# A change to a kernel

A Trainium2 kernel in raw Bass. Each change is traced through the code before it is run; then its result is given, and at the end why.

## The inputs

From the reference program:

~~~python
kernel_name = 'mk_gnn_resnorm_d2_gnn_r8_6b9563'
~~~

The reference program's inputs, by name, type and shape:

~~~text
x: float32 [6250, 96]
src: int32 [206250]
dst: int32 [206250]
edge_attr_4: float32 [206250, 4]
L0_gnn_W_node: float32 [96, 96]
L0_gnn_b_node: float32 [96]
L0_gnn_g_node: float32 [96]
L0_gnn_beta_node: float32 [96]
L0_gnn_W_edge: float32 [4, 96]
L0_gnn_b_edge: float32 [96]
L0_gnn_g_edge: float32 [96]
L0_gnn_beta_edge: float32 [96]
L0_gnn_W_msg: float32 [288, 96]
L0_gnn_b_msg: float32 [96]
L0_gnn_g_msg: float32 [96]
L0_gnn_beta_msg: float32 [96]
L1_gnn_W: float32 [3, 96, 96]
L1_gnn_att_src: float32 [3, 4, 24]
L1_gnn_att_dst: float32 [3, 4, 24]
L1_gnn_bias: float32 [3, 96]
~~~

## The kernel

This version passes the check below. Parts that the changes do not touch are left out, as marked.

~~~python
from contextlib import ExitStack
import concourse.bass as bass
from concourse import mybir
ALU = mybir.AluOpType
ACT = mybir.ActivationFunctionType
AX = mybir.AxisListType
F32 = mybir.dt.float32
I32 = mybir.dt.int32
BF16 = mybir.dt.bfloat16
P = 128
N, E, D, DE = 6250, 206250, 96, 4
LAYERS, H = 3, 4
C = D // H
EPS = 1e-5
SLOPE = 0.2
GAIN = 1 / SLOPE - 1
TPG = 7
GE = P * TPG
NG = -(-E // GE)
EPAD = NG * GE
NT = -(-N // P)
NPAD = NT * P
RING = 8
RING_M = 32
TOLD_M = 16
IDX_M = 4
CHUNK = 8
CHUNKS_A_GROUP = 13
NC = -(-NG // CHUNK)
IW = CHUNK * TPG
LAG = 4
LAG_M = 28
PACE_M = RING_M + RING_M // 8
WA = 32
NWA = NPAD // WA
SPARE_A = 2
TW = D + 1 + H
WX = TW + H
MW = D + 1
ROW_A = D + 4
TBW = WA + 4
PARTS = [(0, 0), (1, 0), (2, 0), (0, 1), (1, 1), (0, 2)]
KE = len(PARTS) * DE
KD = KE + 2
DIGIT = 7
QUADS_A = [[("row", -4), ("row", -3), ("row", -2), ("row", -1)],
           [("row", 0), ("row", 1), ("ready", 0), ("ready", 1)],
           [("table", 0), ("table", 1), ("slot", 0), ("slot", 1)],
           [("row", 0), ("row", 1), ("table", 0), ("table", 1)],
           [("table", -3), ("table", -2), None, None],
           [("slot", -3), ("slot", -2), None, None]]
QUADS_M = [[("ready", -1), ("ready", 0), ("ready", 1), ("slot_m", -1)],
           [("slot_m", 0), ("window", 0), ("window", 1), ("shift", 0)],
           [("shift", 1), ("node", -2), ("node", -1), None],
           [("edges", 2), ("edges", 3), ("node", 2), ("node", 3)],
           [("edges", 0), ("edges", 1), ("node", 0), ("node", 1)]]
LISTW = 64
AT_A, AT_M = 0, 4 * len(QUADS_A)
TOP = EPAD
BACK, STEPS_AT = 4, 8
PAIRS = NG * NWA // 2 + 2
LIST = -(-PAIRS // P) * P
CH = 512
FULL = E // CH
SPAN = 8
SURE = 4
KG = -(-NG // P)
MASKED = -1e30
# ... lines 69 to 75 stand in the diff
            return ctx.enter_context(nc.sbuf_tensor(name, shape, dt))
        def dram(name, shape, dt=F32):
            return nc.dram_tensor(name, shape, dt).ap()
        names = []
        def sem(name):
            names.append(name)
            return ctx.enter_context(nc.semaphore(name))
        table_m = dram("table_m", (NPAD, D))
        table_a = dram("table_a", (NPAD, TW))
        steps = dram("steps", (LIST, LISTW), I32)
        table_b = dram("table_b", (NPAD + WA, D))
        edge_parts = dram("edge_parts", (KD, EPAD), BF16)
        iota = sb("iota", [P, 2 * P])
        part = sb("part", [P, 1])
        part_i = sb("part_i", [P, 4], I32)
        ident = sb("ident", [P, P])
        ones = sb("ones", [P, P])
        dstf = sb("dstf", [P, (NG + 1) * TPG])
        ctl = sb("ctl", [1, 8], I32)
        ends = sb("ends", [1, NG], I32)
        select = sb("select", [P, WA, TBW])
        base_w = sb("base_w", [P, NWA + 1])
        pshift = sb("pshift", [P, WA])
        idx = sb("idx", [P, IDX_M, IW], I32)
        store = sb("store", [P, RING * TPG * TW + (NWA + SPARE_A) * ROW_A])
        rows = store[:, 0:RING * TPG * TW].rearrange("p (r j c) -> p r j c", r=RING, j=TPG)
        XT = sb("XT", [D + 1, NPAD + WA])
        xn = sb("xn", [P, NT, D])
        big = store[:, RING * TPG * TW:]
        w_all = sb("w_all", [D + 1, LAYERS, WX])
        bias_all = sb("bias_all", [D, LAYERS])
        w_l = sb("w_l", [D + 1, WX])
        bias_l = sb("bias_l", [D, 1])
        small = sb("small", [P, 64])
        rowsb = sb("rowsb", [P, 8, D])
        work = sb("work", [P, 8008])
        lnst = sb("lnst", [P, NT, 6])
        lnmv = sb("lnmv", [P, NT, 2])
        lnr = sb("lnr", [P, NT])
        ps = ctx.enter_context(nc.psum_tensor("ps", [P, 8, 512], F32))
        def bank(b, rows_, cols):
            return ps[0:rows_, b, 0:cols]
        s_e, s_dsti, s_we, s_cols, s_xw, s_late, s_ctl, s_xmem, s_xin = (
            sem(n) for n in ("s_e", "s_dsti", "s_we", "s_cols", "s_xw", "s_late", "s_ctl", "s_xmem", "s_xin"))
        s_iota = sem("s_iota")
        s_const = sem("s_const")
        s_v = sem("s_v")
        s_a = sem("s_a")
        s_p = sem("s_p")
        s_q = sem("s_q")
        wt = dict(
            Wn=sb("sWn", [D, D]), W1=sb("sW1", [D, D]), W2=sb("sW2", [D, D]), W3=sb("sW3", [D, D]),
 cols=sb("cols", [D, 8]),
            We6=sb("sWe6", [KE, D]), We_b=sb("sWe_b", [KE, D], BF16), We_dst=sb("sWe_dst", [KD, P], BF16),
            WT=sb("sWT", [D, LAYERS, D]), att=sb("att", [D, LAYERS, 2 * H]),
        )
        cols = wt["cols"]
        node_fix = sb("node_fix", [D + 1, D])
        sum_fix = sb("sum_fix", [D + 1, D])
        def split(dve, counted, v, parts):
            for k, p in enumerate(parts):
# ... lines 137 to 153 left out
        dst_c, dst_d = (store[:, 0:RING * TPG * TW][:, k * DSEG:(k + 1) * DSEG].bitcast(I32) for k in range(2))
# ... lines 155 to 158 left out
        lo_hi_i = sb("lohi", [P, 2 * KG], I32)
# ... lines 160 to 166 left out
        got_i = work[:, 6144 + LISTW:6144 + 2 * LISTW].bitcast(I32)
        FIELDS = ("q", "group", "base", "ready", "slot", "slot_m", "edges", "row", "table", "window", "shift", "node")
        of = {f: work[:, 5120 + 8 * k:5120 + 8 * k + STEPS_AT] for k, f in enumerate(FIELDS)}
        INTS = ("group", "ring", "ring_m", "base", "window", "table")
        int_of = {f: work[:, 5632 + 8 * k:5632 + 8 * k + STEPS_AT].bitcast(I32) for k, f in enumerate(INTS)}
# ... lines 172 to 179 left out
        lift = sb("lift", [D, P])
# ... lines 181 to 191 left out
        def load(eng, to, of, counted):
            eng.dma_start(to, of).then_inc(counted, 16)
        spare_w = work[0:KE, 1700:1700 + D]
        with nc.Block() as block:
            @block.sync
            def _(sp):
                dsti = work[:, 0:NG * TPG].bitcast(I32)
                load(sp, e_all, edge_view(edgeT), s_e)
                load(sp, dsti, dstg, s_dsti)
                load(sp, dst_c, dst.rearrange("(p n) -> p n", p=P), s_dst)
                with nc.allow_non_contiguous_dma(reason="columns of channels"):
                    for k in range(len(PARTS)):
                        load(sp, wt["We6"][k * DE:(k + 1) * DE, :], We, s_we)
                    for k, v in enumerate((bn, gn, betan, be, ge, betae, gm, betam)):
# ... lines 206 to 209 left out
                for e in range(3):
                    sp.wait_ge(s_split, 1 + 2 * e)
                    for k, (of_e, _) in enumerate(PARTS):
# ... lines 213 to 220 left out
                chunks = sp.value_load(ctl[0:1, 1:2], min_val=1, max_val=LIST // P)
                with sp.Fori(0, chunks) as c:
                    sp.wait_ge(s_rec, c + 1)
                    sp.dma_start(steps[bass.ds(c * P, P), :], got_i).then_inc(s_sent, 16)
# ... lines 225 to 228 left out
            def _(pool):
# ... lines 230 to 235 left out
            def _(act):
                load(act, XT[0:D, 0:NPAD], xT, s_xw)
                for k in range(2):
                    load(act, wt[f"W{k + 1}"][:], Wm[k * D:(k + 1) * D, :], s_xw)
                load(act, wt["Wn"][:], Wn, s_late)
                load(act, wt["W3"][:], Wm[2 * D:3 * D, :], s_late)
                with nc.allow_non_contiguous_dma(reason="columns of channels"):
# ... lines 243 to 265 left out
            def _(pe):
# ... lines 267 to 303 left out
                for b in range(NB):
# ... lines 305 to 307 left out
                    pe.matmul(bank(2 + b % 2, D, n), wt["Wn"][:], XT[0:D, b * 512:b * 512 + n],
                              start=True, stop=True).then_inc(s_n, 1)
            @block.vector
            def _(dve):
# ... lines 312 to 345 left out
                for k, (of_digit, by, op) in enumerate(zip(digits, (DIGIT, (1 << DIGIT) - 1), (ALU.arith_shift_right, ALU.bitwise_and))):
# ... lines 347 to 352 left out
                dve.tensor_copy(dstf[:, TPG:], work[:, 0:NG * TPG].bitcast(I32)).then_inc(s_const, 1)
# ... lines 354 to 402 left out
                dve.sem_inc(s_ctl, 1)
                link(dve.tensor_scalar(small[:, 26:27], part[:], 2.0, float(-BACK), ALU.mult, ALU.add))
                link(dve.tensor_scalar(of["q"], iota[:, 0:STEPS_AT], small[:, 26:27], None, ALU.add))
                link(dve.memset(got, 0.0))
                dve.wait_ge(s_we, 16 * len(PARTS))
                we = wt["We6"][:]
                for v in (1, 2):
                    lead = DE * min(k for k, (_, w) in enumerate(PARTS) if w == v)
                    link(dve.tensor_copy(wt["We_b"][:], we))
                    link(dve.tensor_scalar(small[0:KE, 2 + v:3 + v], part[0:KE, :], float(lead), None, ALU.is_ge))
                    link(dve.tensor_scalar(spare_w, wt["We_b"][:], small[0:KE, 2 + v:3 + v], None, ALU.mult))
                    link(dve.tensor_tensor(we, we, spare_w, ALU.subtract))
                dve.tensor_copy(wt["We_dst"][0:KE, 0:D], we)
                def over_groups(v):
                    return v.unsqueeze(2).broadcast_to([P, STEPS_AT, NG])
                def over_steps(v):
                    return v.unsqueeze(1).broadcast_to([P, STEPS_AT, NG])
                chunks = dve.value_load(ctl[0:1, 1:2], min_val=1, max_val=LIST // P)
                with dve.Fori(0, chunks) as c:
                    n = 0
                    def link(ins):
                        nonlocal n
                        n += 1
                        ins.then_inc(s_l, 1)
                        dve.wait_ge(s_l, OPS * c + n)
                    OPS = 15
                    link(dve.tensor_tensor(hit, over_steps(endv[:, 0, :]), over_groups(of["q"]), ALU.is_le))
                    link(dve.tensor_reduce(of["group"], hit, AX.X, ALU.add))
                    link(dve.tensor_tensor(hit, over_steps(iota[:, 0:NG]), over_groups(of["group"]), ALU.is_equal))
                    link(dve.tensor_tensor(hit, hit, over_steps(endv[:, 1, :]), ALU.mult))
                    link(dve.tensor_reduce(of["base"], hit, AX.X, ALU.add))
                    link(dve.scalar_tensor_tensor(of["base"], of["q"], float(WA), of["base"], ALU.mult, ALU.add))
                    dve.tensor_scalar(of["group"], of["group"], float(NG - 1), None, ALU.min)
                    link(dve.tensor_scalar(of["base"], of["base"], float(NPAD), 0.0, ALU.min, ALU.max))
                    dve.tensor_copy(int_of["group"], of["group"])
                    link(dve.tensor_copy(int_of["base"], of["base"]))
                    dve.tensor_scalar(int_of["ring"], int_of["group"], RING - 1, None, ALU.bitwise_and)
                    dve.tensor_scalar(int_of["ring_m"], int_of["group"], RING_M - 1, None, ALU.bitwise_and)
                    dve.tensor_scalar(int_of["window"], int_of["base"], 5, None, ALU.arith_shift_right)
                    link(dve.tensor_scalar(int_of["table"], int_of["base"], WA - 1, None, ALU.bitwise_and))
                    for f, of_int in (("window", "window"), ("table", "table"), ("shift", "table")):
                        dve.tensor_copy(of[f], int_of[of_int])
                    dve.tensor_copy(of["node"], of["base"])
                    dve.tensor_copy(of["slot_m"], int_of["ring_m"])
                    link(dve.tensor_copy(of["slot"], int_of["ring"]))
                    dve.tensor_scalar(of["edges"], of["group"], float(GE), None, ALU.mult)
                    dve.tensor_scalar(of["ready"], of["group"], 1.0, float(TPG), ALU.add, ALU.mult)
                    dve.tensor_scalar(of["row"], of["window"], float(ROW_A), None, ALU.mult)
                    link(dve.tensor_scalar(of["slot_m"], of["slot_m"], float(TPG * D), None, ALU.mult))
                    dve.tensor_scalar(of["slot"], of["slot"], float(TPG * TW), None, ALU.mult)
                    link(dve.tensor_scalar(of["table"], of["table"], float(TBW), None, ALU.mult))
                    for k, entry in enumerate(e for quad in (*QUADS_A, *QUADS_M) for e in quad):
                        if entry:
                            f, d = entry
                            last = dve.tensor_copy(got[:, k:k + 1], of[f][:, d + BACK:d + BACK + 1])
                    link(last)
                    link(dve.tensor_copy(got_i, got))
                    dve.sem_inc(s_rec, 1)
                    link(dve.tensor_scalar(of["q"], of["q"], float(2 * P), None, ALU.add))
                    assert n == OPS
                    dve.wait_ge(s_sent, 16 * c + 16)
                dve.wait_ge(s_w, 1)
                got_w = ps[0:D, 4, 256:256 + LAYERS * 2 * H].rearrange("p (l k h) -> p l k h", l=LAYERS, k=2)
# ... lines 466 to 472 stand in the diff
            eng.wait_ge(counted, register)
        sp_wanted, dve_wanted, pe_wanted = (e.alloc_register(f"wanted{k}") for k, e in enumerate((nc.sync, nc.vector, nc.tensor)))
        most = PAIRS - 2
        bounds = dict(row=(0, NWA * ROW_A), ready=(TPG, NG * TPG), window=(0, NWA), table=(0, (WA - 1) * TBW),
                      slot=(0, (RING - 1) * TPG * TW), slot_m=(0, (RING_M - 1) * TPG * D), edges=(0, EPAD - GE),
                      node=(0, NPAD), shift=(0, WA - 1))
        def listed(eng, quads, at_quads, wanted, i):
            k0, k1 = wanted[0], wanted[-1] + 1
            _, values = nc.values_load_multi_w_load_instructions(
                steps[bass.ds(i, 1), at_quads + 4 * k0:at_quads + 4 * k1], engines=[eng.engine], min_val=0, max_val=TOP,
                skip_runtime_bounds_check_because="the list is made of steps within these bounds")
            return {e: nc.s_assert_within(v, *bounds[e[0]], skip_runtime_bounds_check_because=
                                          "the list is made of steps within these bounds")
                    for e, v in zip(sum(quads[k0:k1], []), values) if e}
        def take_pairs(eng, quads, at_quads, wanted, step, last_apart=False):
            pairs = SURE + eng.value_load(ctl[0:1, 0:1], min_val=NG // 2 - SURE, max_val=most - SURE)
            def told_of(i):
                return listed(eng, quads, at_quads, wanted, i) if wanted else {}
            def pair(i, told, live):
                for par in (0, 1):
                    step(2 * i + par, par, lambda lag: live(par, lag), lambda f, lag: told[f, par - lag])
            ends_told = [told_of(pairs + k) for k in range(-1 if last_apart else 0, 2)]
            pair(0, told_of(0), lambda par, lag: lag <= par)
            pair(1, told_of(1), lambda par, lag: lag <= 2 + par)
            with eng.Fori(2, pairs - 1 if last_apart else pairs) as i:
                pair(i, told_of(i), lambda par, lag: True)
            if last_apart:
                pair(pairs - 1, ends_told[0], lambda par, lag: lag >= 0)
            pair(pairs, ends_told[-2], lambda par, lag: lag > par)
            pair(pairs + 1, ends_told[-1], lambda par, lag: lag > 2 + par)
        def release(sp, g):
            _, (end,) = nc.values_load_multi_w_load_instructions(
                ends[0:1, bass.ds(g, 1)], engines=[sp.engine], min_val=1, max_val=NG * (NWA + 1),
                skip_runtime_bounds_check_because="every group has one step or more, and no more than the windows")
            wait_positive(sp, shared["done"], end, sp_wanted)
            sp.sem_inc(shared["freed"], 1)
        def edge_block(quads, at_quads, table, width, emit, passes):
# ... lines 510 to 541 stand in the diff
                            release(sp, g - LAG)
                @block.gpsimd
                def _(pool):
                    def gather(g, k, c):
                        if k % CHUNK == 0:
                            pool.wait_ge(s_idx[k // CHUNK], c * 16 + 16)
                        if not (isinstance(g, int) and g < RING):
                            pool.wait_ge(freed, g - (RING - 1))
# ... lines 550 to 556 stand in the diff
                    for g in range(2 * CHUNK):
                        gather(g, g, 0)
                        if g == 1:
                            for v in emit.cleared_within:
                                pool.sem_clear(v)
                    with pool.Fori(1, NG // (2 * CHUNK)) as i:
                        for k in range(2 * CHUNK):
                            gather(i * (2 * CHUNK) + k, k, i)
                    for g in range(NG // (2 * CHUNK) * 2 * CHUNK, NG):
                        gather(g, g % (2 * CHUNK), g // (2 * CHUNK))
                @block.vector
                def _(dve):
                    take_pairs(dve, quads, at_quads, emit.vector_quads, emit.vector(dve))
                @block.scalar
                def _(act):
                    act.preload_act_table(ACT.Exp)
                    take_pairs(act, quads, at_quads, emit.scalar_quads, emit.scalar(act))
                @block.tensor
                def _(pe):
                    take_pairs(pe, quads, at_quads, emit.tensor_quads, emit.tensor(pe))
        TAIL = E - FULL * CH
        MACRO = FULL // SPAN
        REST = FULL - MACRO * SPAN
        e_in = work[0:KE, 0:SPAN * CH].bitcast(BF16).rearrange("p (b n) -> p b n", b=2)
        relu_u = work[0:D, 4704:4704 + 4 * CH].rearrange("p (b n) -> p b n", b=4)
        RING_END = RING_M * TPG * D
        estat = store[0:D, RING_END:RING_END + (FULL + 1) * 6].rearrange("p (n s) -> p n s", s=6)
        eq = work[:, 0:2 * TPG * WA].rearrange("p (s j n) -> p s j n", s=2, j=TPG)
        uT = work[:, 448:448 + 2 * GE].rearrange("p (s e) -> p s e", s=2)
        squares = work[:, 2240:2240 + TPG * D].rearrange("p (j c) -> p j c", j=TPG)
        square_sums = work[:, 2912:2912 + D]
        group_squares = work[:, 2912 + D:2912 + 2 * D]
        weights = work[:, 4096:4096 + 2 * D].rearrange("p (s c) -> p s c", s=2)
        bias_b = work[D:, 4288:4288 + D]
        vsum = work[:, 4704:4704 + TPG * D].rearrange("p (j c) -> p j c", j=TPG)
        rr = work[:, 5376:5376 + 2 * TPG * MW].rearrange("p (s j c) -> p s j c", s=2, j=TPG)
        edges_in = work[0:KD, 6752:6752 + GE].bitcast(BF16).rearrange("p (s e) -> p s e", s=2)
        b_in = work[D:, 7648:7648 + 2 * D].rearrange("p (s c) -> p s c", s=2)
        inside = small[:, 44:44 + 2 * TPG].rearrange("p (s j) -> p s j", s=2)
        selects = select[:].rearrange("p b k -> p (b k)")
        HALVES = [(0, 4), (4, TPG)]
        def rows_of(slot):
            return rows.rearrange("p r j c -> p (r j c)")[:, bass.ds(slot, TPG * TW)].rearrange("p (j c) -> p j c", c=TW)
        def message_rows(slot):
            return store[:, bass.ds(slot, TPG * D)].rearrange("p (j c) -> p j c", c=D)
        s_ein = [sem(f"s_ein{b}") for b in range(2)]
        s_u = sem("s_u")
        s_ru = sem("s_ru")
        s_st = sem("s_st")
        s_ew = sem("s_ew")
        s_sq = sem("s_sq")
        s_nodes = sem("s_nodes")
        s_nfix = sem("s_nfix")
        s_node = sem("s_node")
        s_node_added = sem("s_node_added")
        s_clear = sem("s_clear")
        s_weights_m = sem("s_weights_m")
        s_midx = [sem(f"s_midx{k}") for k in range(IDX_M)]
        s_edges = [sem(f"s_edges{k}") for k in range(2)]
        s_bin = [sem(f"s_bin{k}") for k in range(2)]
        m_sems = {n: sem(n) for n in (
            "eq_ready", "win_ready", "eqt_ready", "u_ready", "ut_ready", "pre_ready", "v_ready",
            "rr_ready", "s_ready", "inside_ready", "squares_ready", "squares_reduced", "squares_added")}
        NODE_BANKS = [4, 5, 6, 0, 1, 2, 3]
        lift_n = sb("lift_n", [D, D + 1])
        def node_bank(b):
            return NODE_BANKS[b % len(NODE_BANKS)]
        with nc.Block() as block:
            @block.sync
            def _(sp):
                def load_chunks(i, b):
                    if not (isinstance(i, int) and i == 0):
                        sp.wait_ge(s_u, 2 * SPAN * i - SPAN + SPAN * b)
                    sp.dma_start(e_in[:, b, :],
                                 edge_parts[0:KE, bass.ds(i * (2 * SPAN * CH) + b * SPAN * CH, SPAN * CH)]).then_inc(s_ein[b], 16)
                def load_indices(c, b):
                    sp.dma_start(idx[:, b, :], src[:, bass.ds(c * IW, IW)]).then_inc(s_midx[b], 16)
# ... lines 634 to 643 left out
                sp.dma_start(xn[0:N - (NT - 1) * P, NT - 1, :], x[(NT - 1) * P:N, :]).then_inc(s_xin, 16)
# ... lines 645 to 650 left out
                def hand_over(k, half_turns):
                    sp.wait_ge(shared[f"gat{k}"], half_turns * (16 * TPG) + 16 * TPG)
                    sp.sem_inc(shared["landed"], TPG)
                for g in range(LAG_M):
                    hand_over(g % TOLD_M, g // TOLD_M)
                    if g % CHUNK == CHUNK - 1:
                        load_indices(g // CHUNK + IDX_M, g // CHUNK)
                LOOPS = (NG - LAG_M - RING_M) // RING_M
                with sp.Fori(0, LOOPS) as i:
                    for u in range(RING_M):
                        k = LAG_M + u
                        hand_over(k % TOLD_M, i * (RING_M // TOLD_M) + k // TOLD_M)
                        if k % CHUNK == CHUNK - 1:
                            load_indices(i * IDX_M + k // CHUNK + IDX_M, k // CHUNK % IDX_M)
                        release(sp, i * RING_M + u)
                for g in range(LAG_M + LOOPS * RING_M, NG):
                    hand_over(g % TOLD_M, g // TOLD_M)
                    if g % CHUNK == CHUNK - 1 and g // CHUNK + IDX_M < NC:
                        load_indices(g // CHUNK + IDX_M, g // CHUNK % IDX_M)
# ... lines 670 to 672 left out
            def _(pool):
                def gather(g, k, turn):
                    if k % CHUNK == 0:
                        pool.wait_ge(s_midx[k // CHUNK], turn * 16 + 16)
                    if not (isinstance(turn, int) and turn == 0 and k < TOLD_M):
                        pool.wait_ge(shared[f"gat{k % TOLD_M}"], (turn * (RING_M // TOLD_M) + k // TOLD_M) * (16 * TPG))
                        pool.sem_inc(shared["paced"], 1)
                    for j in range(TPG):
                        at = k % CHUNK * TPG + j
                        pool.indirect_dma_start(store[:, (k * TPG + j) * D:(k * TPG + j + 1) * D], None, table_m,
                                                bass.IndirectOffsetOnAxis(ap=idx[:, k // CHUNK, at:at + 1], axis=0)).then_inc(shared[f"gat{k % TOLD_M}"], 16)
# ... lines 684 to 692 left out
                def gather_later(i, k):
                    pool.wait_ge(shared["freed"], i * RING_M + (k - (RING_M - 1)))
# ... lines 695 to 702 left out
            def _(pe):
# ... lines 704 to 745 left out
                def edge_product(q, par):
                    pe.wait_ge(s_edges[par], q * 8 + (16 - 8 * par))
                    if not (isinstance(q, int) and q < 2):
# ... lines 749 to 754 left out
                def message_product(k, par):
# ... lines 756 to 758 left out
                    if not (isinstance(k, int) and k == 0):
# ... lines 760 to 766 left out
                def node_sums(k, par):
                    pe.wait_ge(s["rr_ready"], k + 1)
                    if not (isinstance(k, int) and k < 2):
                        pe.wait_ge(shared["done"], k - 1)
# ... lines 771 to 782 left out
            def _(act):
# ... lines 784 to 807 left out
                def load_edges(par, column):
                    act.dma_start(edges_in[:, par, :], edge_parts[:, bass.ds(column, GE)]).then_inc(s_edges[par], 16)
                def load_b(par, node):
                    act.dma_start(b_in[:, par, :], table_b[bass.ds(node, WA), :]).then_inc(s_bin[par], 16)
                act.wait_ge(s_tab_b, 16 * 2)
                first = listed(act, QUADS_M, AT_M, (4,), 0)
                for par in range(2):
                    load_edges(par, first["edges", par])
                    load_b(par, first["node", par])
                def edge_relu(q, par):
                    act.wait_ge(s["u_ready"], q + 1)
                    if not (isinstance(q, int) and q < 2):
# ... lines 820 to 822 left out
                def message(k, par):
                    act.wait_ge(s["v_ready"], k + 1)
                    if not (isinstance(k, int) and k < 2):
                        act.wait_ge(s["s_ready"], k - 1)
                    nc.scalar.activation(rr[:, par, :, 0:D], vsum, ACT.Relu).then_inc(s["rr_ready"], 1)
                def square(k, par):
                    act.wait_ge(s["rr_ready"], k + 1)
                    act.wait_ge(s["inside_ready"], k + 1)
                    if not (isinstance(k, int) and k == 0):
# ... lines 832 to 835 left out
                def step(q, par, live, at):
                    if live(0):
                        edge_relu(q, par)
                    if live(-2):
                        load_edges(par, at("edges", -2))
# ... lines 841 to 848 left out
            def _(dve):
                s = m_sems
                dve.memset(xn[:, NT - 1, :], 0.0).then_inc(s_xmem, 1)
                for b in range(NB):
                    m = min(512, N - b * 512)
# ... lines 854 to 870 left out
                with dve.Fori(0, FULL // 4) as i:
                    for j in range(4):
                        dve.wait_ge(s_ru, 4 * i + j + 1)
                        dve.bn_stats(estat[:, bass.ds(4 * i + j, 1), :].rearrange("p n s -> p (n s)"), relu_u[:, j, :]).then_inc(s_st, 1)
# ... lines 875 to 904 left out
                def accumulate(k, par, at):
                    dve.wait_ge(s["s_ready"], k + 1)
                    if isinstance(k, int) and k == 0:
                        dve.wait_ge(s_clear, 1)
                    else:
                        dve.wait_ge(shared["done"], k)
                    sums = acc_m[:, bass.ds(at("node", 2), WA)]
                    dve.tensor_tensor(sums, sums, ps[0:MW, 6 + par, 0:WA], ALU.add).then_inc(shared["done"], 1)
                def add_squares(k, par):
                    dve.wait_ge(s["squares_ready"], k + 1)
                    if not (isinstance(k, int) and k == 0):
# ... lines 916 to 919 left out
                def match_turned(q, par, at):
                    dve.wait_ge(s["u_ready"], q + 1)
                    if not (isinstance(q, int) and q < 2):
                        dve.wait_ge(s["pre_ready"], 2 * q - 2)
                    dve.tensor_scalar(uT[D:, par].rearrange("p (b n) -> p b n", b=2), ps[D:, 2 * par:2 * par + 2, 0:GE // 2],
                                      base_w[D:, bass.ds(at("window", 0), 1)], pshift[D:, bass.ds(at("shift", 0), 1)],
# ... lines 926 to 928 left out
                def match(q, par, at):
                    d = dstf[:, bass.ds(at("ready", 0), TPG)]
                    dve.scalar_tensor_tensor(eq[:, par], d.unsqueeze(2).broadcast_to([P, TPG, WA]), base_w[:, bass.ds(at("window", 0), 1)],
                                             iota[:, bass.ds(at("shift", 0), WA)].unsqueeze(1).broadcast_to([P, TPG, WA]),
# ... lines 933 to 935 left out
                def add_source(k, par, at):
                    wait_positive(dve, shared["landed"], at("ready", 1), dve_wanted)
                    if not (isinstance(k, int) and k == 0):
# ... lines 939 to 967 left out
        folded = store[:, 0:RING * TPG * TW][:, 0:NT * D].rearrange("p (t c) -> p t c", c=D)
        rden = sb("rden", [P, NWA])
# ... lines 970 to 982 left out
        def pair_of(row, column):
            return big[:, bass.ds(row, 2 * ROW_A)].rearrange("p (k c) -> p k c", k=2)[:, :, column]
        class Attention:
            sems = shared
# ... lines 987 to 996 left out
            def vector(dve):
                s = a_sems
                def accumulate(k, par, at):
                    dve.wait_ge(s["parted"], k + 1)
                    for v in range(2):
                        a = big[:, bass.ds(at("row", 4) + v * ROW_A, D + 1)]
                        last = dve.scalar_tensor_tensor(a, a, keep[:, par, v:v + 1], part_sums[:, par, v, :], ALU.mult, ALU.add)
                    last.then_inc(shared["done"], 1)
                def maximum(k, par, at):
                    dve.wait_ge(s["positive_ready"], k + 1)
                    dve.sem_inc(s["turned"], 1)
# ... lines 1008 to 1011 left out
                def mismatch(q, par, at):
                    wait_positive(dve, shared["landed"], at("ready", 0), dve_wanted)
                    if isinstance(q, int) and q == 1:
                        dve.wait_ge(s["a_ready"], 1)
                    d = dstf[:, bass.ds(at("ready", 0), TPG)].unsqueeze(2).broadcast_to([P, TPG, WA])
                    dve.scalar_tensor_tensor(ne, d, big[:, bass.ds(at("row", 0) + BASE, 1)],
                                             selects[:, bass.ds(at("table", 0), WA)].unsqueeze(1).broadcast_to([P, TPG, WA]),
                                             ALU.subtract, ALU.not_equal).then_inc(s["ne_ready"], 1)
                def mask(q, par, at):
# ... lines 1021 to 1023 left out
                    source = rows_of(at("slot", 0))[:, :, D + 1:D + 1 + H].unsqueeze(3).broadcast_to([P, TPG, H, WA])
                    dve.tensor_tensor(masked[:, par], pen.unsqueeze(2).broadcast_to([P, TPG, H, WA]), source, ALU.add).then_inc(s["a_ready"], 1)
# ... lines 1026 to 1038 left out
                def step(q, par, live, at):
# ... lines 1040 to 1044 left out
                    if live(4):
                        if not live(0):
                            dve.wait_ge(shared["done"], q - 4)
# ... lines 1048 to 1052 left out
            def scalar(act):
# ... lines 1054 to 1059 left out
                def copy_probs(k, par, at):
                    act.wait_ge(s["pt_ready"], k + 1)
                    if not (isinstance(k, int) and k < 2):
# ... lines 1063 to 1065 left out
                def exponentials(k, par, at):
                    act.wait_ge(s["shift_ready"], k + 1)
                    if not (isinstance(k, int) and k < 2):
                        act.wait_ge(shared["done"], k - 1)
# ... lines 1070 to 1072 left out
                def parts(k, par, at):
                    act.wait_ge(s["o_ready"], k + 1)
                    for v in range(2):
                        last = nc.scalar.activation(part_sums[:, par, v, :], ps[:, 6 + par, 0:D + 1], ACT.Copy,
                                                    scale=selects[:, bass.ds(at("table", 3) + WA + v, 1)])
                    last.then_inc(s["parted"], 1)
                def prepare(q, par, at):
                    if not (isinstance(q, int) and q < 2):
                        act.wait_ge(s["positive_ready"], q - 1)
                    nc.scalar.activation(both[:, par, 0:1], big[:, bass.ds(at("row", 0) + ROW_A + LOGIT, 1)], ACT.Copy,
                                         scale=selects[:, bass.ds(at("table", 0) + WA + 1, 1)]).then_inc(s["both_ready"], 1)
                    nc.scalar.activation(cur[:, par], selects[:, bass.ds(at("table", 0) + WA, 4)], ACT.Copy)
                    act.wait_ge(s["both_ready"], q + 1)
                    nc.scalar.activation(alone[:, par:par + 1], big[:, bass.ds(at("row", 0) + LOGIT, 1)], ACT.Identity,
                                         bias=both[:, par, 0:1],
                                         scale=selects[:, bass.ds(at("table", 0) + WA, 1)]).then_inc(s["alone_ready"], 1)
# ... lines 1089 to 1101 left out
            def tensor(pe):
                s = a_sems
                def turn_probs(k, par, at):
                    pe.wait_ge(s["p_ready"], k + 1)
                    if not (isinstance(k, int) and k == 0):
# ... lines 1107 to 1110 left out
                def turn_mask(q, par, at):
                    pe.wait_ge(s["a_ready"], q + 1)
                    if not (isinstance(q, int) and q < 2):
# ... lines 1114 to 1118 left out
                def weighted_sums(k, par, at):
                    pe.wait_ge(s["pts_ready"], k + 1)
                    if not (isinstance(k, int) and k < 2):
                        pe.wait_ge(shared["done"], k - 1)
# ... lines 1123 to 1152 left out
        def logits(dve, t0, t1):
            for h in range(H):
                for q in range(QUARTERS):
                    last = dve.tensor_scalar(acc[h * WA:(h + 1) * WA, QUARTERS * t0 + q:QUARTERS * t1:QUARTERS, LOGIT],
                                             stage[q * WA:(q + 1) * WA, t0:t1, TW + h], GAIN, None, ALU.mult)
# ... lines 1158 to 1188 left out
        lnshift = sb("lnshift", [P, NT])
        with nc.Block() as block:
            @block.tensor
            def _(pe):
# ... lines 1193 to 1204 left out
                def turn(b):
# ... lines 1206 to 1212 left out
                for b in range(NB + 4):
                    if b < NB:
                        add_up(b)
                    if 3 <= b < NB + 3:
                        turn(b - 3)
# ... lines 1218 to 1224 left out
            def _(act):
# ... lines 1226 to 1248 left out
            def _(dve):
# ... lines 1250 to 1256 left out
                link(dve.tensor_reduce(total, acc_m[0:D, 0:N], AX.X, ALU.add))
# ... lines 1258 to 1307 left out
            def _(pool):
# ... lines 1309 to 1321 left out
            def _(sp):
                for c in range(NCH):
                    t0, t1 = span(c)
                    sp.wait_ge(s_first, chunks[c][-1] + 1)
                    sp.dma_start(table_rows[:, t0:t1, :], stage[:, t0:t1, 0:TW]).then_inc(s_first_table, 16)
                sp.wait_ge(s_first_table, 16 * NCH)
        b_sems = {n: sem(n) for n in ("s_weights", "s_rden", "s_fold", "s_fold_pool", "s_turn", "s_x", "s_product", "s_stage", "s_table")}
        Attention.cleared_within = tuple(b_sems.values())
        with nc.Fori(0, LAYERS - 1) as l:
            edge_block(QUADS_A, AT_A, table_a, TW, Attention, l)
            with nc.Block() as block:
                @block.gpsimd
                def _(pool):
# ... lines 1335 to 1337 left out
                    for v in (*cleared, *a_sems.values()):
                        pool.sem_clear(v)
                @block.scalar
                def _(act):
                    nc.scalar.activation(bias_l[:], bias_all[:, bass.ds(l, 1)], ACT.Copy)
                    nc.scalar.activation(w_l[:], w_all[:, bass.ds(l + 1, 1), :].rearrange("p l c -> p (l c)"),
# ... lines 1344 to 1360 left out
                def _(dve):
# ... lines 1362 to 1369 left out
                def _(pe):
                    def turn(b):
# ... lines 1372 to 1380 left out
                    for b in range(NB + 1):
                        if b < NB:
                            turn(b)
# ... lines 1384 to 1389 left out
                def _(sp):
                    for c in range(NCH):
                        t0, t1 = span(c)
                        sp.wait_ge(b_sems["s_stage"], chunks[c][-1] + 1)
                        sp.dma_start(table_rows[:, t0:t1, :], stage[:, t0:t1, 0:TW]).then_inc(b_sems["s_table"], 16)
                    sp.wait_ge(b_sems["s_table"], 16 * NCH)
        edge_block(QUADS_A, AT_A, table_a, TW, Attention, LAYERS - 1)
# ... lines 1397 to 1408 left out
        with nc.Block() as block:
            @block.tensor
            def _(pe):
                pe.matmul(ps[:, 0, 0:D], ones[0:1, :], rowsb[0:1, 1, :], start=True, stop=True).then_inc(s_row, 1)
            @block.gpsimd
            def _(pool):
# ... lines 1415 to 1420 left out
                    pool.wait_ge(s_biased, 2 * c + 1)
                    pool.tensor_scalar(v, v, 0.0, None, ALU.max).then_inc(s_biased, 1)
                    pool.wait_ge(s_biased, 2 * c + 2)
                    pool.tensor_tensor(xn[:, t0:t1, :], xn[:, t0:t1, :], v, ALU.add).then_inc(s_res, 1)
            @block.scalar
            def _(act):
                nc.scalar.activation(rowsb[:, 7, 0:1], ones[:, 0:1], ACT.Sqrt)
                for c in range(NCH):
                    t0, t1 = span(c)
                    act.wait_ge(s_var5, c + 1)
                    nc.scalar.activation(lnr[:, t0:t1], lnr[:, t0:t1], ACT.Sqrt).then_inc(s_root5, 1)
                    act.wait_ge(s_scaled5, c + 1)
                    for t in range(t0, t1):
                        last = nc.scalar.activation(xn[:, t, :], xn[:, t, :], ACT.Identity, bias=lnshift[:, t:t + 1], scale=lnr[:, t:t + 1])
                    last.then_inc(s_fin, 1)
            @block.vector
            def _(dve):
                n = 0
                def link(ins):
                    nonlocal n
                    n += 1
                    ins.then_inc(s_d5, 1)
                    dve.wait_ge(s_d5, n)
                def measure(c):
                    t0, t1 = span(c)
                    dve.wait_ge(s_res, c + 1)
                    for t in range(t0, t1):
                        last = dve.bn_stats(lnst[:, t, :], xn[:, t, :])
                    link(last)
                    for t in range(t0, t1):
                        last = dve.bn_aggr(lnmv[:, t, :], lnst[:, t, :])
                    link(last)
                    dve.tensor_scalar(lnr[:, t0:t1], lnmv[:, t0:t1, 1], EPS, None, ALU.add).then_inc(s_var5, 1)
                def scale(c):
                    t0, t1 = span(c)
                    dve.wait_ge(s_root5, c + 1)
                    link(dve.reciprocal(lnr[:, t0:t1], lnr[:, t0:t1]))
                    dve.scalar_tensor_tensor(lnshift[:, t0:t1], lnmv[:, t0:t1, 0], -1.0, lnr[:, t0:t1], ALU.mult, ALU.mult).then_inc(s_scaled5, 1)
                dve.wait_ge(s_row, 1)
                dve.tensor_copy(rowsb[:, 6, :], ps[:, 0, 0:D]).then_inc(s_row, 1)
                divisors(dve, s_den)
                for c in range(NCH + 2):
                    if c < NCH:
                        fold(dve, c, range(QUARTERS)).then_inc(s_last, 1)
                    if c >= 2:
                        scale(c - 2)
                    if 1 <= c < NCH + 1:
                        measure(c - 1)
            @block.sync
            def _(sp):
                for c in range(NCH):
                    t0, t1 = span(c)
                    whole = min(t1, NT - 1)
                    sp.wait_ge(s_fin, c + 1)
                    if whole > t0:
                        sp.dma_start(out[t0 * P:whole * P, :].rearrange("(t p) c -> p t c", p=P), xn[:, t0:whole, :]).then_inc(s_out, 16)
                    if t1 == NT:
                        sp.dma_start(out[(NT - 1) * P:N, :], xn[0:N - (NT - 1) * P, NT - 1, :]).then_inc(s_out, 16)
                sp.wait_ge(s_out, 16 * OUTS)
_RENAME = dict(
    Wn="L0_gnn_W_node", bn="L0_gnn_b_node", gn="L0_gnn_g_node", betan="L0_gnn_beta_node",
# ... lines 1482 to 1488 stand in the diff
    import concourse.bacc as _bacc
    from concourse import mybir as _mybir
    from concourse.bass_utils import run_bass_kernel_spmd as _run
    given = {k: _np.ascontiguousarray(inputs[v]) for k, v in _RENAME.items()}
    x = _np.ascontiguousarray(inputs["x"])
    given["x"] = x
    given["xT"] = _np.concatenate([x.T, _np.zeros((D, NPAD - N), x.dtype)], axis=1)
# ... lines 1496 to 1501 stand in the diff
    given["edgeT"] = _np.concatenate([attr.T, _np.zeros((DE, EPAD - E), attr.dtype)], axis=1)
    given["WlT"] = _np.ascontiguousarray(_np.transpose(given["Wl"], (0, 2, 1)))
    nc = _bacc.Bacc("TRN2", target_bir_lowering=False, num_devices=1)
    arrays, args = {}, []
    for name in _ORDER:
        a = _np.ascontiguousarray(given[name])
        arrays[f"in_{name}_dram"] = a
        args.append(nc.dram_tensor(f"in_{name}_dram", a.shape, _mybir.dt.from_np(a.dtype), kind="ExternalInput").ap())
    args.append(nc.dram_tensor("out_0_dram", (N, D), _mybir.dt.float32, kind="ExternalOutput").ap())
    gnn_kernel(nc, *args)
    r = _run(nc, [arrays], core_ids=[0])
    return r.results[0]["out_0_dram"]
~~~

## The check

Each version is built for the chip and then run in the instruction-level simulator with its race detector on. The run must end, and the outputs must be finite and agree with the reference within bounds. A version can fail by a data race, a semaphore race, a deadlock, NaN or inf, wrong values, a read of memory that it has not written, or a refusal by the build. The simulator fills memory that was never written with NaN and refuses most reads of bytes that still belong to an earlier tile.

## Change 1, to the kernel above

~~~diff
--- before.py
+++ after.py
@@ -69,7 +69,7 @@
 FLOOR = 1e20
 PENALTY = 3e30
 PADDED = 1e9
-def gnn_kernel(nc, x, xT, src, dst, dstg, edgeT, Wn, bn, gn, betan, We, be, ge, betae,
+def gnn_kernel(nc, x, xT, src, src_row, dst, dstg, edgeT, Wn, bn, gn, betan, We, be, ge, betae,
                Wm, bm, gm, betam, Wl, WlT, att_src, att_dst, bias, out):
     with ExitStack() as ctx:
         def sb(name, shape, dt=F32):
@@ -466,7 +466,9 @@
                 dve.tensor_copy(w_all[0:D, :, D + 1:TW], got_w[:, :, 0, :])
                 dve.tensor_copy(w_all[0:D, :, TW:WX], got_w[:, :, 1, :])
         shared = {f"gat{k}": sem(f"gat{k}") for k in range(TOLD_M)}
-        shared |= {n: sem(n) for n in ("idx0", "idx1", "landed", "paced", "done", "freed")}
+        shared |= {n: sem(n) for n in ("idx0", "idx1", "landed", "paced", "done", "freed", "row_list", "row_landed", "tile_placed", "list_seen", "rows_seen")}
+        sp_list = sb("sp_list", [1, P], I32)
+        sp_tile = sb("sp_tile", [P, TW])
         cleared = [v for n, v in shared.items() if not n.startswith("gat")]
         def wait_positive(eng, counted, value, register):
             eng.reg_alu(register, value, 0, ALU.max)
@@ -510,32 +512,58 @@
             s_idx = [emit.sems[f"idx{k}"] for k in range(2)]
             s_gat = [emit.sems[f"gat{k}"] for k in range(RING)]
             landed, paced, done, freed = (emit.sems[n] for n in ("landed", "paced", "done", "freed"))
+            SPAN_G = 2 * CHUNK
+            SP_GROUP = (SPAN_G - 1 + RING) % SPAN_G
             with nc.Block() as block:
                 @block.sync
                 def _(sp):
                     def load_indices(c, b):
                         sp.dma_start(idx[:, b, :], src[:, bass.ds(c * IW, IW)]).then_inc(s_idx[b], 16)
-                    def hand_over(k, turn):
-                        sp.wait_ge(s_gat[k], before[len(range(k, NG, RING))] + turn * (16 * TPG) + 16 * TPG)
+                    def hand_over(k, turn, spans=0):
+                        a_span = 2 * TPG - (k == SP_GROUP % RING)
+                        sp.wait_ge(s_gat[k], before[gathered[k]] + spans * (16 * a_span) + turn * (16 * TPG) + 16 * TPG)
                         sp.sem_inc(landed, TPG)
-                    gathered = {len(range(k, NG, RING)): len(range(k, NG, TOLD_M)) for k in range(RING)}
-                    before = {n: sp.snap(passes * (16 * TPG * n) + 16 * TPG * m) if not isinstance(passes, int)
-                              else 16 * TPG * (passes * n + m) for n, m in gathered.items()}
+                    LOOPS = (NG - LAG - RING) // SPAN_G
+                    gathered = {k: (TPG * len(range(k, NG, RING)) - LOOPS * (k == SP_GROUP % RING), TPG * len(range(k, NG, TOLD_M)))
+                                for k in range(RING)}
+                    before = {(n, m): sp.snap(passes * (16 * n) + 16 * m) if not isinstance(passes, int)
+                              else 16 * (passes * n + m) for n, m in set(gathered.values())}
                     for c in range(2):
                         load_indices(c, c)
                     for g in range(LAG):
                         hand_over(g, 0)
-                    SPAN_G = 2 * CHUNK
-                    LOOPS = (NG - LAG - RING) // SPAN_G
+                    def load_row_list(g):
+                        sp.dma_start(sp_list[:], src_row[bass.ds(g, 1), :]).then_inc(emit.sems["row_list"], 16)
+                    def load_rows(r0, r1):
+                        _, listed_rows = nc.values_load_multi_w_load_instructions(
+                            sp_list[0:1, r0:r1], engines=[sp.engine], min_val=0, max_val=N - 1,
+                            skip_runtime_bounds_check_because="the sources of edges are nodes")
+                        for p, v in zip(range(r0, r1), listed_rows):
+                            sp.dma_start(sp_tile[p:p + 1, 0:width], table[bass.ds(v, 1), :]).then_inc(emit.sems["row_landed"], 16)
+                    def place_tile(i):
+                        sp.wait_ge(emit.sems["row_landed"], i * (16 * P) + 16 * P)
+                        sp.sem_inc(emit.sems["rows_seen"], 1)
+                        sp.dma_start(rows[:, SP_GROUP % RING, TPG - 1, 0:width], sp_tile[:, 0:width]).then_inc(emit.sems["tile_placed"], 16)
+                        sp.wait_ge(emit.sems["tile_placed"], i * 16 + 16)
+                        sp.sem_inc(emit.sems["rows_seen"], 1)
+                    load_row_list(SPAN_G + SP_GROUP)
                     with sp.Fori(0, LOOPS) as i:
                         for u in range(SPAN_G):
                             k = LAG + u
-                            hand_over(k % RING, 2 * i + k // RING)
+                            hand_over(k % RING, k // RING, i)
                             if k % CHUNK == CHUNK - 1:
                                 load_indices(2 * i + k // CHUNK + 2, k // CHUNK % 2)
                             release(sp, i * SPAN_G + u)
+                            if u == 0:
+                                sp.wait_ge(emit.sems["row_list"], i * 16 + 16)
+                                sp.sem_inc(emit.sems["list_seen"], 1)
+                            if u < SPAN_G - 1:
+                                load_rows(P * u // (SPAN_G - 1), P * (u + 1) // (SPAN_G - 1))
+                            else:
+                                load_row_list(i * SPAN_G + 2 * SPAN_G + SP_GROUP)
+                                place_tile(i)
                     for g in range(LAG + LOOPS * SPAN_G, NG):
-                        hand_over(g % RING, g // RING)
+                        hand_over(g % RING, g // RING - 2 * LOOPS, LOOPS)
                         if g % CHUNK == CHUNK - 1 and g // CHUNK + 2 < NC:
                             load_indices(g // CHUNK + 2, g // CHUNK % 2)
                         if g - LAG + RING < NG:
@@ -550,7 +578,7 @@
                         if not (isinstance(g, int) and g < emit.paced_from):
                             pool.wait_ge(emit.steps_told, g - emit.lead)
                             pool.sem_inc(paced, 1)
-                        for j in range(TPG):
+                        for j in range(TPG - (k == SP_GROUP and not isinstance(g, int))):
                             at = k % CHUNK * TPG + j
                             pool.indirect_dma_start(rows[:, k % RING, j, 0:width], None, table,
                                                     bass.IndirectOffsetOnAxis(ap=idx[:, k // CHUNK, at:at + 1], axis=0)).then_inc(s_gat[k % RING], 16)
@@ -1482,7 +1510,7 @@
     We="L0_gnn_W_edge", be="L0_gnn_b_edge", ge="L0_gnn_g_edge", betae="L0_gnn_beta_edge",
     Wm="L0_gnn_W_msg", bm="L0_gnn_b_msg", gm="L0_gnn_g_msg", betam="L0_gnn_beta_msg",
     Wl="L1_gnn_W", att_src="L1_gnn_att_src", att_dst="L1_gnn_att_dst", bias="L1_gnn_bias")
-_ORDER = ["x", "xT", "src", "dst", "dstg", "edgeT", "Wn", "bn", "gn", "betan", "We", "be", "ge", "betae",
+_ORDER = ["x", "xT", "src", "src_row", "dst", "dstg", "edgeT", "Wn", "bn", "gn", "betan", "We", "be", "ge", "betae",
           "Wm", "bm", "gm", "betam", "Wl", "WlT", "att_src", "att_dst", "bias"]
 def kernel(**inputs):
     import numpy as _np
@@ -1496,6 +1524,7 @@
     source, target = _np.asarray(inputs["src"]), _np.asarray(inputs["dst"])
     source = _np.concatenate([source, _np.zeros(NC * CHUNK * GE - E, source.dtype)])
     given["src"] = source.reshape(NC * CHUNK, P, TPG).transpose(1, 0, 2).reshape(P, NC * IW)
+    given["src_row"] = source.reshape(NC * CHUNK, P, TPG)[:, :, TPG - 1]
     given["dst"] = _np.concatenate([target, _np.full(EPAD - E, NPAD - 1, target.dtype)])
     given["dstg"] = given["dst"].reshape(NG, P, TPG).transpose(1, 0, 2).reshape(P, NG * TPG)
     attr = _np.asarray(inputs["edge_attr_4"])
~~~

### Trace

1. The diff, hunk by hunk.
- Signature, `_ORDER` and host code: new DRAM input `src_row`, built as `source.reshape(NC * CHUNK, P, TPG)[:, :, TPG - 1]`.
- Semaphores: `row_list`, `row_landed`, `tile_placed`, `list_seen`, `rows_seen` join `shared`, and so `cleared`.
- SBUF: `sp_list` [1,128] int32 and `sp_tile` [128,101] fp32.
- `hand_over` and `before`: new counts for `s_gat[7]`.
- SP loop: loads a row list, issues 128 row DMAs, then one tile copy into `rows[:, 7, 6]`.
- Pool gather: one gather fewer for `k == SP_GROUP` when `g` is not an int.

2. Constants. GE=896, NG=231, NC=29, TW=101 and SPAN_G=16. SP_GROUP=(15+8)%16=7, and LOOPS=(231-4-8)//16=13. Pool's `pool.Fori(1, NG // (2 * CHUNK))` runs i=1..13, so 13 groups are shortened: 23, 39, ..., 215. SP's Fori runs i=0..12 and places 13 tiles. The two counts agree. Groups 7 and 224..230 use int `g` and keep seven gathers.

3. Does `s_gat[7]` still meet its waits?
- Group 7 gives 112 and group 15 gives 224. Group 23 adds 96, for 320, and group 31 gives 432.
- The wait has a_span=13. For i=0 it asks for 112 and 224. For i=1, k=7 it asks 208+112=320, and for k=15 it asks 208+224=432.
- Tail, group 215: 13*208+(26-26)*112+112=2816. Actual: 27*112-13*16=2816.
- Group 223: 2704+224=2928, and 28*112-208=2928.
- Other slots: a_span=14, and at i=1, k=16 the wait is 224+336=560, the fifth group of slot 0.

All match.

4. The `before` offset across passes. For slot 7, n=7*28-13=183, so 16*183=2928 a pass, which is the final count above. m=7*14=98, from message groups 7..215 in steps of 16. For slots 0..6, n=7*29=203 and m=7*15=105. The set has two keys and every lookup finds one. `gat` semaphores are excluded from `cleared`, so accumulation across passes is right.

5. Are the rows those that the dropped gather would have fetched? Index column `k % CHUNK * TPG + 6` of group g, partition p, is `source[g,p,6]`, which is `src_row[g,p]`. The first list load is group 16+7=23. Iteration i then loads i*16+39, the group placed in iteration i+1. The largest index is 12*16+39=231, and `src_row` has 232 rows, so the access stays in bounds. The `load_rows` ranges `P * u // 15` for u=0..14 tile 0..128 without a gap. Values are correct.

6. Can the tile land on a slot still being read? Iteration i first runs `release(sp, i * SPAN_G + u)` with u=15, which waits for `done` of group 16i+15, the previous user of slot 7. Only afterwards does `place_tile(i)` write for group 16i+23. Pool asks `freed` for g-7=16i+16 releases, the same point. Pool writes j=0..5 and SP writes j=6, which are disjoint columns. This closes.

7. Do consumers see the tile? SP waits for `tile_placed` at i*16+16 in iteration i. The hand-over of group 16(i+1)+7 is at u=3 of iteration i+1 (for i=12, group 215, in the tail), later on the same SP, and its `sp.sem_inc(landed, TPG)` follows that wait. The consumers wait on `landed`. Ordered.

8. Is `sp_tile` safe? All 128 row DMAs share `row_landed`, and the wait asks for the whole sum, 2048 per iteration and 26624 at the end. Per the Trainium skill's page on DMA, only the full increment says that the data landed, and here the full sum is required. The next iteration's rows are issued after the `tile_placed` wait, so the copy has finished reading. Every byte of `sp_tile[:, 0:101]` is written before the copy reads it. Closed.

9. Deadlock? The row loads depend only on the list and on `table_a`, finished in an earlier block behind `sp.wait_ge(s_first_table, 16 * NCH)` or the `s_table` twin. `place_tile` waits only for SP's own DMAs. Its release of group 16i+15 needs groups already handed over, up to 16i+19. No cycle.

10. Space. Growth is 404+512=916 bytes a partition. The larger printed tensors are store 101824, XT 25216, xn 18816, work 32032, dstf 6496, select 4608, the `wt` group 3648 and rowsb 3072. With the small ones the printed sum is about 207000 before the change, so about 207900 against about 212,800. About 5 KiB remains; allocations on lines left out could take it, but nothing printed does. The operands are plain HWDGE copies without cast, legal from SP.

11. Is every `row_list` increment waited for? Loads: one before the loop plus one in each of 13 iterations, 14 in all, 224 counts. Waits: `sp.wait_ge(emit.sems["row_list"], i * 16 + 16)` for i=0..12, at most 208. The fourteenth DMA, issued in iteration 12 for group 231, fills `sp_list` and raises the semaphore from 208 to 224, and nothing waits for it. The tail loop `for g in range(LAG + LOOPS * SPAN_G, NG)` contains only `hand_over`, `load_indices` and `release`; then the pool section begins.

12. Does anything else order that DMA?
- The next block runs `for v in (*cleared, *a_sems.values()): pool.sem_clear(v)`, and `row_list` is in `cleared`. The engines' meeting at the block boundary would order engine instructions, not this SP DMA's increment. The Trainium skill's page on DMA gives the completion semaphore as the only ordering an author has.
- Some of the kernel's own blocks close with explicit waits such as `sp.wait_ge(b_sems["s_table"], 16 * NCH)`, which fits that reading.

So the clear and the last +16 are unordered. If the increment came after the clear, the next pass would start at 16 and its first wait, for 16, could pass on the old increment.

13. A second effect of the same DMA: in pass 1 `load_row_list(SPAN_G + SP_GROUP)` writes `sp_list` again while the old write was never waited for on its own semaphore. This comes after the clear.

14. Other clears. `row_landed` (13*2048) and `tile_placed` (13*16) are waited for in full. `list_seen` and `rows_seen` are raised by SP itself, without a DMA, so the block boundary covers them. Only `row_list` is left open.

15. Weighing. Counts, values, slot reuse and progress hold. The fault is the unwaited fourteenth list load, against the clear after pass 0. In simulated time the DMA would land long before, so only an order-based detector objects, and it is switched on. The forecast is a semaphore race on `row_list`, with a remaining chance of a pass if the block's end settles outstanding DMAs.

Verdict before the run: it fails with a semaphore race (chance of passing: 38 in 100).

### Result

The version failed with a semaphore race.

~~~text
SemaphoreRace: Pool (I-9777) clears semaphore 157:row_list from 224 to 0 but is not ordered after these increments of it, which may then land after it:
  SP (I-7010) (incremented it to 224)
~~~

## Trying a fix

Steps 11 and 12 found this fault. The message's SP increment of `row_list` to 224 is the fourteenth list load, and Pool's clear from 224 to 0 is the unordered one. SP must wait for 224 after its loop; that also covers the reuse of `sp_list` in step 13.

~~~diff
--- before.py
+++ after.py
@@ -563,4 +563,5 @@
                                 load_row_list(i * SPAN_G + 2 * SPAN_G + SP_GROUP)
                                 place_tile(i)
+                    sp.wait_ge(emit.sems["row_list"], LOOPS * 16 + 16)
                     for g in range(LAG + LOOPS * SPAN_G, NG):
                         hand_over(g % RING, g // RING - 2 * LOOPS, LOOPS)
~~~

With 13 loops the new wait asks for 13*16+16=224, exactly what 14 loads deliver, so it cannot hang. The load's completion then precedes the block's end, Pool's clear and the next pass's write of `sp_list`. `row_landed` and `tile_placed` are already waited for in full. The remaining risk is a second fault hidden in a later pass or in the values; it weighs little. Chance of passing: 87 in 100.

The patched version passed the check.

The patched version passes, so the wait for 224 can be met and the race report is gone; it was not run on a chip. The patch cures the fault. It puts the wait for the last list load ahead of SP's tail hand-overs, index loads and releases. The same wait after the tail loop, still inside SP's section, would also come before Pool's clear; no run tested that place.

## Why change 1 failed

The deciding rule is that a clear must be ordered after every earlier increment; the Trainium skill's page on DMA gives the completion semaphore as the ordering an author has, so for this SP list load's increment that takes a wait which counts it. Before the change no list load existed, and the index loads stop at `g // CHUNK + 2 < NC`, so none is left without a wait.

On a chip, an increment that landed after the clear could let the next pass's wait for 16 pass early. Whether it could outlast the whole tail is not run, so harm is unclear.

The trace in hindsight. Step 11 decided it, by setting the loads against the waits; its count holds.

Step 12 inferred that the block boundary does not order this SP DMA's increment; no printed line shows that, and the message settles it. Step 10's total leaves room only if allocations on left-out lines fit; the build went through and the patched version passed, which closes that doubt, as it does the counts in steps 3 to 5 as far as a simulator goes.

The reuse of `sp_list` across passes in step 13 concerns the same unwaited DMA; the message does not report it, and the patched version's wait covers it.

To carry over. Where a loop prefetches one transfer ahead on a semaphore that is cleared between passes, count the DMA increments against the largest wait: the prefetch of the last trip must either not be issued or be ordered before the clear, here by a wait that counts it.
